# A change to a kernel

A Trainium2 kernel in raw Bass. Each change is traced through the code before it is run; then its result is given, and at the end why.

## The inputs

From the reference program:

~~~python
kernel_name = 'mk_adj_ffn_d2_adj_r2_067f51'
~~~

The reference program's inputs, by name, type and shape:

~~~text
x: float32 [2048, 256]
adj: float32 [2048, 2048]
L0_gnn_W_sa: float32 [256, 256]
L0_gnn_a_sa: float32 [1, 512]
L0_gnn_W_gcnb: float32 [256, 256]
L0_gnn_b_gcnb: float32 [256]
L0_gnn_Wa: float32 [1, 512]
L0_gnn_ba: float32 [1]
L0_gnn_Wb: float32 [1, 512]
L0_gnn_bb: float32 [1]
L0_ffn_gate_w: float32 [256, 8]
L0_ffn_gate_b: float32 [8]
L0_ffn_w1: float32 [8, 256, 1024]
L0_ffn_b1: float32 [8, 1024]
L0_ffn_w2: float32 [8, 1024, 256]
L0_ffn_b2: float32 [8, 256]
L1_gnn_W: float32 [4, 64, 64]
L1_gnn_V: float32 [4, 2, 64, 1]
L1_gnn_enc_bn_gamma: float32 [256]
L1_gnn_enc_bn_beta: float32 [256]
L1_gnn_enc_mlp_W: float32 [256, 256]
L1_gnn_enc_mlp_b: float32 [256]
L1_gnn_enc_mlp_bn_gamma: float32 [256]
L1_gnn_enc_mlp_bn_beta: float32 [256]
L1_gnn_dec_mlp_W: float32 [256, 256]
L1_gnn_dec_mlp_b: float32 [256]
L1_gnn_dec_mlp_bn_gamma: float32 [256]
L1_gnn_dec_mlp_bn_beta: float32 [256]
L1_ffn_Wg: float32 [256, 8]
L1_ffn_bg: float32 [8]
L1_ffn_W1: float32 [8, 256, 1024]
L1_ffn_b1: float32 [8, 1024]
L1_ffn_W2: float32 [8, 1024, 256]
L1_ffn_b2: float32 [8, 256]
~~~

## The kernel

This version passes the check below. Parts that the changes do not touch are left out, as marked.

~~~python
from contextlib import ExitStack
import concourse.bass as bass
from concourse import mybir
F32 = mybir.dt.float32
BF16 = mybir.dt.bfloat16
F32R = mybir.dt.float32r
I32 = mybir.dt.int32
U32 = mybir.dt.uint32
ALU = mybir.AluOpType
ACT = mybir.ActivationFunctionType
AX_X = mybir.AxisListType.X
P = 128
N = 2048
NT = N // P
D = 256
KC = D // P
E = 8
F = 1024
FT = F // P
TOP = 2
BLK = 256
BT = BLK // P
NB = (TOP * N + E * (BLK - 1)) // BLK
ST = NB * BT
# ... lines 25 to 28 left out
ds = bass.ds
# ... lines 30 to 33 left out
class Shared:
    pass
class Chain:
    def __init__(self, eng, sem):
        self.eng, self.sem, self.count = eng, sem, 0
    def did(self, ins):
        ins.then_inc(self.sem, 1)
        self.count += 1
    def settle(self):
        self.eng.wait_ge(self.sem, self.count)
    def link(self, ins):
        self.did(ins)
        self.settle()
# ... lines 47 to 51 left out
def layer_norm_vector(k, dve, chain, var_ready, std_ready, tile_ready, x_ready=None):
# ... lines 53 to 60 left out
    chain.settle()
    v.tensor_scalar(k.ln_var[:], k.ln_mv[:, :, 1], LN_EPS, None, ALU.add).then_inc(var_ready, 1)
    dve.wait_ge(std_ready, 1)
    chain.link(v.reciprocal(k.ln_rstd[:], k.ln_std[:]))
    rstd_of(chain, v, k.ln_rstd[:], k.ln_var[:], k.ln_tmp[:], None)
    for n in range(NT):
        v.tensor_scalar(k.xn[:, n, :], k.x[:, n, :], k.ln_mv[:, n, 0:1], k.ln_rstd[:, n:n + 1],
                        ALU.subtract, ALU.mult).then_inc(tile_ready, 1)
# ... lines 69 to 75 stand in the diff
            pe.wait_ge(pair_sb, q - 1)
        for c in range(KC):
            for t in range(2):
# ... lines 79 to 84 stand in the diff
        k.nc.scalar.activation(k.xnT[:, :, q * 2 * P:(q + 1) * 2 * P],
                               ps[:, q % 2, :].rearrange("p (c t) -> p c t", c=KC), ACT.Copy).then_inc(pair_sb, 1)
def phase_load(k, I):
    nc = k.nc
    RING = 4
    with ExitStack() as ctx:
        adj_rows = ctx.enter_context(nc.sbuf_tensor("adj_rows", [P, RING, N], F32))
        vec_rows = ctx.enter_context(nc.sbuf_tensor("vec_rows", [VEC_ROWS, P], F32))
# ... lines 93 to 99 left out
        ps_xn = ctx.enter_context(nc.psum_tensor("ps_xn_a", [P, 2, 512], F32))
# ... lines 101 to 105 left out
        vec_ps, vec_sb, b1_sb, b1_out = k.sem("vec_ps"), k.sem("vec_sb"), k.sem("b1_sb"), k.sem("b1_out")
        dve_done, var_ready, std_ready = k.sem("dve_done_a"), k.sem("var_a"), k.sem("std_a")
        tile_ready, pair_ps, pair_sb = k.sem("tile_a"), k.sem("pair_ps_a"), k.sem("pair_sb_a")
# ... lines 109 to 123 left out
        with nc.Block() as block:
            @block.sync
            def _(sp):
                for q in range(4):
                    sp.dma_start(k.x[:, 4 * q:4 * q + 4, :], xv[:, 4 * q:4 * q + 4, :]).then_inc(x_in[q], 16)
                def load(i, u, first):
                    if not first:
                        sp.wait_ge(adj_ps, (i - RING + 1) * GR)
                    sp.dma_start(adj_rows[:, u, :], I["adj"][ds(i * P, P), :]).then_inc(adj_in[u], 16)
# ... lines 133 to 137 left out
                sp.wait_ge(b1_sb, 2)
                sp.dma_start(k.b1_dram, b1_cols[:]).then_inc(b1_out, 16)
                sp.wait_ge(b1_out, 16)
            @block.gpsimd
            def _(pool):
# ... lines 143 to 150 left out
                g.iota(iota_i[:], pattern=[[1, P]], base=0, channel_multiplier=0).then_inc(consts, 1)
                g.iota(lane_i[:], pattern=[[1, 1]], base=1, channel_multiplier=1).then_inc(consts, 1)
                g.iota(tile_i[:], pattern=[[1, TOP * NT]], base=0, channel_multiplier=0).then_inc(consts, 1)
                g.iota(spare_i[:], pattern=[[P, ST]], base=TOP * N + 1, channel_multiplier=1).then_inc(consts, 1)
                pool.wait_ge(consts, 8)
                g.tensor_copy(k.iota[:], iota_i[:]).then_inc(consts, 1)
                g.tensor_copy(k.lane_id[:], lane_i[:]).then_inc(consts, 1)
                g.tensor_copy(k.tile_id[:].rearrange("p c n -> p (c n)"), tile_i[:]).then_inc(consts, 1)
                g.tensor_copy(k.spare[:], spare_i[:]).then_inc(consts, 1)
            @block.scalar
            def _(act):
# ... lines 162 to 164 left out
                act.dma_start(b1_rows[:, 0, :], I["L0_ffn_b1"].rearrange("e (m p) -> (e m) p", p=P)).then_inc(rows_in, 16)
                act.dma_start(b1_rows[:, 1, :], I["L1_ffn_b1"].rearrange("e (m p) -> (e m) p", p=P)).then_inc(rows_in, 16)
# ... lines 167 to 172 left out
                for l in range(2):
                    nc.scalar.activation(b1_cols[:, l, :], ps_vec[:, 128 + 64 * l:192 + 64 * l], ACT.Copy).then_inc(b1_sb, 1)
# ... lines 175 to 206 left out
            def _(dve):
                chain = Chain(dve, dve_done)
                layer_norm_vector(k, dve, chain, var_ready, std_ready, tile_ready, x_in)
                with dve.Fori(0, NT) as i:
                    for g in (1, 3):
                        dve.wait_ge(adj_ps, i * GR + g + 1)
                        nc.vector.tensor_copy(k.adjT[:, 4 * g:4 * g + 4, ds(i * P, P)],
                                              ps_adj[:, g, :].rearrange("p (j t) -> p j t", j=4)).then_inc(adj_sb_dve, 1)
# ... lines 215 to 219 left out
def phase_gnn0(k, I):
    nc = k.nc
    HALF = NT // 2
# ... lines 223 to 225 left out
    with ExitStack() as ctx:
        def sb(name, shape, dt=F32):
            return ctx.enter_context(nc.sbuf_tensor(name, shape, dt))
# ... lines 229 to 251 left out
        with ExitStack() as pctx, nc.Block() as block:
# ... lines 253 to 256 left out
            def _(dve):
# ... lines 258 to 275 left out
                for n in range(NT):
# ... lines 277 to 280 left out
                    v.tensor_tensor(conv_lo[:, n, :], ps_c[:, n % 2, 0:W], conv_hi[:, n, :].bitcast(F32), ALU.subtract).then_inc(proj_sb, 1)
# ... lines 282 to 302 left out
            def _(act):
                for n in range(NT):
                    act.wait_ge(proj_ps, n + 1)
                    nc.scalar.activation(hA[:, n, 0:D], ps_h[:, n % 2, 0:D], ACT.Copy).then_inc(proj_h, 1)
                for q in range(4):
                    act.wait_ge(left_ps, q + 1)
                    nc.scalar.activation(s_left[:, q * 512:(q + 1) * 512], ps_left[:, q, :], ACT.Copy).then_inc(left_sb, 1)
        with ExitStack() as pctx, nc.Block() as block:
            ps = pctx.enter_context(nc.psum_tensor("ps_half", [P, HALF, 512], F32))
# ... lines 312 to 336 left out
            AHEAD = RING - 1
            @block.scalar
            def _(act):
# ... lines 340 to 355 left out
                for half in range(2):
                    for j in range(NT):
# ... lines 358 to 362 left out
                        if NT - 1 - AHEAD <= j:
                            step = j - (NT - 1 - AHEAD)
# ... lines 365 to 378 left out
            def _(dve):
                v = nc.vector
                def leaky(half, j):
# ... lines 382 to 384 left out
                    v.scalar_tensor_tensor(out=ebuf[:, j % RING, :], in0=zbuf[:, j % 2, :], scalar=0.01,
                                           in1=zbuf[:, j % 2, :], op0=ALU.mult, op1=ALU.max).then_inc(leaky_ready, 1)
                def mask_edge(half, j):
                    dve.wait_ge(exp_ready, half * NT + j + 1)
                    v.tensor_tensor(ebuf[:, j % RING, :], ebuf[:, j % RING, :], k.adjT[:, j, half * HW_:(half + 1) * HW_],
                                    ALU.mult).then_inc(edge_ready, 1)
                def conv_out(half):
                    for i in range(HALF):
                        dve.wait_ge(conv_ps, half * HALF + i + 1)
                        v.tensor_tensor(b[:, i, :], ps[:, i, 0:D], k.b_gcnb[:], ALU.add)
                        v.tensor_tensor(gate[:, i, :], ps[:, i, D:W], small[:, half * HALF + i, 1:3], ALU.add).then_inc(conv_sb, 1)
# ... lines 396 to 398 left out
                def half_end(half):
                    dve.wait_ge(gate_ready, half + 1)
                    v.tensor_scalar(gate[:], gate[:], 0.5, 0.5, ALU.mult, ALU.add).then_inc(half_chain, 1)
                    dve.wait_ge(edge_used, (half + 1) * NT)
                    v.tensor_scalar(inv[:], ps[:, :, D:D + 1].rearrange("p i o -> p (i o)"), 1e-5, None, ALU.add).then_inc(half_chain, 1)
# ... lines 404 to 406 left out
                    v.tensor_tensor(inv[:], inv[:], gate[:, :, 0], ALU.mult).then_inc(half_chain, 1)
                    dve.wait_ge(half_chain, half * 4 + 4)
                    for i in range(HALF):
                        if half:
                            dve.wait_ge(x_done, (half - 1) * HALF + i + 1)
                        v.tensor_scalar(a[:, i, :], ps[:, i, 0:D], inv[:, i:i + 1], None, ALU.mult).then_inc(att_sb, 1)
                    for i in range(HALF):
                        dve.wait_ge(att_sb, HALF + half * HALF + i + 1)
                        v.scalar_tensor_tensor(out=a[:, i, :], in0=b[:, i, :], scalar=gate[:, i, 1:2], in1=a[:, i, :],
                                               op0=ALU.mult, op1=ALU.add).then_inc(mix_ready, 1)
                    for i in range(HALF):
                        dve.wait_ge(sig_ready, half * HALF + i + 1)
                        v.tensor_scalar(a[:, i, :], a[:, i, :], 0.5, 0.5, ALU.mult, ALU.add).then_inc(sum_ready, 1)
# ... lines 420 to 429 left out
            def _(pool):
                for n in range(NT):
                    pool.wait_ge(sum_ready, n + 1)
                    nc.gpsimd.tensor_tensor(k.x[:, n, :], k.x[:, n, :], a[:, n % HALF, :], ALU.add).then_inc(x_done, 1)
def block_norm(k, name):
    nc = k.nc
    with ExitStack() as ctx, nc.Block() as block:
        ps_xn = ctx.enter_context(nc.psum_tensor("ps_xn_" + name, [P, 2, 512], F32))
        dve_done, var_ready, std_ready = k.sem("dve_done_" + name), k.sem("var_" + name), k.sem("std_" + name)
        tile_ready, pair_ps, pair_sb = k.sem("tile_" + name), k.sem("pair_ps_" + name), k.sem("pair_sb_" + name)
        @block.vector
        def _(dve):
            layer_norm_vector(k, dve, Chain(dve, dve_done), var_ready, std_ready, tile_ready)
        @block.scalar
        def _(act):
            layer_norm_sqrt(k, act, var_ready, std_ready)
            transpose_xn_scalar(k, act, ps_xn, pair_ps, pair_sb)
# ... lines 447 to 453 stand in the diff
        def sb(nm, shape, dt=F32):
            return ctx.enter_context(nc.sbuf_tensor(f"{nm}_{name}", shape, dt))
        prob = sb("prob", [P, NT, E])
        stat = sb("stat", [P, NT])
        top = sb("top", [P, NT, E])
        top_i = sb("top_i", [P, NT, E], U32)
        pick = sb("pick", [P, NT, TOP])
        hot = sb("hot", [P, TOP, NT, E])
        both = sb("both", [P, NT, E])
        ahead = sb("ahead", [P, 2, NT, E])
        total = sb("total", [P, NT, E])
        blocks = sb("blocks", [P, E])
        ends = sb("ends", [P, 2, E])
# ... lines 467 to 474 stand in the diff
        holder, token_f, wrap = sb("holder", [P, ST]), sb("token_f", [P, ST]), sb("wrap", [P, ST])
        ps_i = ctx.enter_context(nc.psum_tensor("ps_i" + name, [P, 512], F32))
        expert_f = sb("expert_f", [P, NB])
        ps_l = ctx.enter_context(nc.psum_tensor("ps_l" + name, [P, 512], F32))
        ps_c = ctx.enter_context(nc.psum_tensor("ps_c" + name, [P, 2, 512], F32))
# ... lines 480 to 506 stand in the diff
                    act.wait_ge(diff_ready, 1)
                    nc.scalar.activation(k.pair_w[:, :, 1], k.pair_w[:, :, 1], ACT.Exp).then_inc(diff_exp, 1)
# ... lines 509 to 514 stand in the diff
                over_e = lambda t: t.rearrange("p (n o) -> p n o", o=1).to_broadcast([P, NT, E])
                link(v.tensor_tensor(prob[:], ps_l[:, 0:NT * E].rearrange("p (n e) -> p n e", e=E),
                                     k.gate_b[:, layer, :].rearrange("p (o e) -> p o e", o=1).to_broadcast([P, NT, E]), ALU.add))
                link(v.tensor_reduce(stat[:], prob[:], AX_X, ALU.max))
                v.tensor_tensor(prob[:], prob[:], over_e(stat[:]), ALU.subtract).then_inc(shifted, 1)
                dve.wait_ge(exped, 1)
                link(v.tensor_reduce(stat[:], prob[:], AX_X, ALU.add))
                link(v.reciprocal(stat[:], stat[:]))
                link(v.tensor_tensor(prob[:], prob[:], over_e(stat[:]), ALU.mult))
# ... lines 524 to 535 left out
                if layer == 0:
                    v.tensor_tensor(k.pair_w[:, :, 1], top[:, :, 1], top[:, :, 0], ALU.subtract).then_inc(diff_ready, 1)
# ... lines 538 to 552 left out
                    link(v.tensor_tensor(ahead[:, 1 - side, sh:NT], ahead[:, side, sh:NT], ahead[:, side, 0:NT - sh], ALU.add))
                    side = 1 - side
                link(v.tensor_scalar(expert_f[:, 0:E], k.iota[:, 0:E], float(BLK), None, ALU.mult))
                link(v.tensor_tensor(cmp8[:], ahead[:, side, NT - 1, :].rearrange("p (e o) -> p e o", o=1).to_broadcast([P, E, E]),
                                     expert_f[:, 0:E].rearrange("p (o b) -> p o b", o=1).to_broadcast([P, E, E]), ALU.is_gt))
                link(v.tensor_reduce(blocks[:], cmp8[:], AX_X, ALU.add))
                link(v.tensor_copy(ends[:, 0], blocks[:]))
                es = 0
                for sh in (1, 2, 4):
# ... lines 562 to 567 stand in the diff
                link(v.tensor_tensor(total[:], total[:], blocks[:].rearrange("p (o e) -> p o e", o=1).to_broadcast([P, NT, E]), ALU.add))
                link(v.tensor_tensor(total[:], total[:], ps_c[:, 0, 0:NT * E].rearrange("p (n e) -> p n e", e=E), ALU.add))
# ... lines 570 to 594 stand in the diff
                link(v.tensor_scalar(wrap[:], holder[:], 0.0, None, ALU.is_equal))
                link(v.tensor_tensor(wrap[:], wrap[:], k.spare[:], ALU.mult))
                chain.did(v.scalar_tensor_tensor(out=k.row_of[:], in0=wrap[:], scalar=-1.0, in1=holder[:], op0=ALU.add, op1=ALU.add))
                link(v.tensor_scalar(token_f[:], holder[:], -1.0, 0.0, ALU.add, ALU.max))
# ... lines 599 to 614 stand in the diff
    PAIRS = FT // 2
# ... lines 616 to 627 stand in the diff
        hid = sb("hid", [P, FT, BLK])
        hid_hi, hid_lo = sb("hid_hi", [P, FT, BLK], F32R), sb("hid_lo", [P, FT, BLK], F32R)
        res = sb("res", [P, 2, BT, D])
        ps_t = ctx.enter_context(nc.psum_tensor("ps_t" + name, [P, 512], F32))
# ... lines 632 to 671 stand in the diff
                    pe.wait_ge(rows_in[u], 16 * BT * (past + 1))
                    if one:
                        pe.wait_ge(rows_split, b)
                    for c in range(KC):
                        for s in range(BT):
                            ins = nc.tensor.transpose(ps_t[:, c * BLK + s * P:c * BLK + (s + 1) * P],
                                                      rows[:, u, s, c * P:(c + 1) * P], k.ident[:])
                    ins.then_inc(turned, 1)
                def products(b, u, past, one, more):
                    pe.wait_ge(rows_split, b + 1)
                    for m in range(FT):
                        if m % HC == 0:
                            pe.wait_ge(w1_split, b * 2 + m // HC + 1)
                        if one and m % 2 == 0:
                            pe.wait_ge(hid_full, (b - 1) * FT + m + 2)
# ... lines 687 to 694 left out
                    for m in range(FT):
                        if m % HC == 0:
                            pe.wait_ge(w2_split, b * 2 + m // HC + 1)
                        if m % 2 == 0:
                            pe.wait_ge(hid_split, b * PAIRS + m // 2 + 1)
                        for s in range(BT):
                            if one and m == 0:
                                pe.wait_ge(y_sb, (b - 1) * BT + s + 1)
# ... lines 703 to 715 left out
            def _(act):
                def high_w1(b, u, past, one):
                    act.wait_ge(w1_in[u], 32 * (past + 1))
                    for h in range(2):
# ... lines 720 to 722 left out
                        nc.scalar.activation(w1_hi[:, :, chunk], w1_sb[:, u, :, chunk], ACT.Copy).then_inc(w1_high, 1)
                def high_w2(b, u, past, h, one):
                    act.wait_ge(w2_in[u], 32 * (past + 1))
# ... lines 726 to 728 left out
                    nc.scalar.activation(w2_hi[:, chunk, :], w2_sb[:, u, chunk, :], ACT.Copy).then_inc(w2_high, 1)
# ... lines 730 to 734 left out
                def step(b, u, past, one, two, more=True):
                    for m in range(FT):
                        if m % 2 == 0:
                            act.wait_ge(hid_ps, b * PAIRS + m // 2 + 1)
                            if one:
                                act.wait_ge(hid_split, (b - 1) * PAIRS + m // 2 + 1)
                        nc.scalar.activation(hid[:, m, :], ps_h[:, m, :], ACT.Relu, bias=b1_sb[:, u, m:m + 1]).then_inc(hid_full, 1)
                        if m == 3:
                            high_w2(b, u, past, 1, one)
                    if more:
                        high_rows(b + 1, 1 - u, one)
                        high_w1(b + 1, 1 - u, past + u, True)
                        high_w2(b + 1, 1 - u, past + u, 0, True)
# ... lines 748 to 757 left out
            def _(dve):
                v = nc.vector
                def low_rows(b, u):
                    dve.wait_ge(rows_high, b + 1)
                    hi, lo = (t[:, u].rearrange("p c t -> p (c t)") for t in (rows_hi, rows_lo))
                    v.tensor_tensor(lo, ps_t[:], hi.bitcast(F32), ALU.subtract).then_inc(rows_split, 1)
                def low_w1(b, u, past):
                    for h in range(2):
                        dve.wait_ge(w1_high, b * 2 + h + 1)
                        chunk = slice(h * HC * P, (h + 1) * HC * P)
                        v.tensor_tensor(w1_lo[:, :, chunk], w1_sb[:, u, :, chunk], w1_hi[:, :, chunk].bitcast(F32),
                                        ALU.subtract).then_inc(w1_split, 1)
                def low_w2(b, u, h):
                    dve.wait_ge(w2_high, b * 2 + h + 1)
                    chunk = slice(h * HC, (h + 1) * HC)
                    v.tensor_tensor(w2_lo[:, chunk, :], w2_sb[:, u, chunk, :], w2_hi[:, chunk, :].bitcast(F32),
                                    ALU.subtract).then_inc(w2_split, 1)
                def step(b, u, past, one, two, more=True):
                    for q in range(PAIRS):
                        pair = slice(2 * q, 2 * q + 2)
                        dve.wait_ge(hid_full, b * FT + 2 * q + 2)
# ... lines 779 to 782 left out
                        v.tensor_tensor(hid_lo[:, pair, :], hid[:, pair, :], hid_hi[:, pair, :].bitcast(F32),
                                        ALU.subtract).then_inc(hid_split, 1)
# ... lines 785 to 790 left out
                    dve.wait_ge(w2_in[u], 32 * (past + 1))
                    dve.wait_ge(y_ps, b * 2 + 2)
                    if two:
                        dve.wait_ge(res_out[u], 16 * BT * past)
                    for s in range(BT):
                        v.tensor_tensor(res[:, u, s, :], ps_y[:, s, 0:D], b2_sb[:, u, :], ALU.add).then_inc(y_sb, 1)
# ... lines 797 to 806 left out
            def _(pool):
                def pick_tokens(b, u, two):
                    if two:
                        pool.wait_ge(turned, b - 1)
                    nc.gpsimd.tensor_copy(token_now[:, u, :], k.token_of[:, ds(b * BT, BT)]).then_inc(picked, 1)
# ... lines 812 to 815 left out
                def step(b, u, past, two, left=3):
                    pool.wait_ge(picked, b + (3 if left >= 2 else 1 + left))
                    if two:
                        pool.wait_ge(res_out[u], 16 * BT * past)
                    nc.gpsimd.tensor_copy(row_now[:, u, :], k.row_of[:, ds(b * BT, BT)]).then_inc(rows_picked, 1)
# ... lines 821 to 823 left out
                    pool.wait_ge(y_sb, (b + 1) * BT)
# ... lines 825 to 844 left out
def phase_combine(k, layer, out=None):
# ... lines 846 to 854 left out
        def _(act):
            for q in range(NT // FOUR):
                if q >= RING:
                    act.wait_ge(added, TOP * FOUR * (q - RING + 1))
                for c in range(TOP):
                    act.dma_start(got[:, q % RING, c], results[:, c, FOUR * q:FOUR * q + FOUR, :]).then_inc(fetched[q % RING], 16)
        @block.vector
        def _(dve):
            for q in range(NT // FOUR):
                dve.wait_ge(fetched[q % RING], 16 * TOP * (q // RING + 1))
                for c in range(TOP):
                    for t in range(FOUR):
                        n = FOUR * q + t
                        if c:
                            dve.wait_ge(added, TOP * FOUR * q + t + 1)
                        nc.vector.scalar_tensor_tensor(out=k.x[:, n, :], in0=got[:, q % RING, c, t, :], scalar=k.pair_w[:, n, c:c + 1],
                                                       in1=k.x[:, n, :], op0=ALU.mult, op1=ALU.add).then_inc(added, 1)
# ... lines 872 to 874 left out
            def _(sp):
                for q in range(4):
                    sp.wait_ge(added, TOP * 4 * (q + 1))
                    sp.dma_start(ov[:, 4 * q:4 * q + 4, :], k.x[:, 4 * q:4 * q + 4, :]).then_inc(stored, 16)
                sp.wait_ge(stored, 64)
def phase_gnn1_project(k, I, g):
    nc = k.nc
    with ExitStack() as ctx, nc.Block() as block:
        def sb(name, shape, dt=F32):
            return ctx.enter_context(nc.sbuf_tensor(name, shape, dt))
# ... lines 885 to 901 left out
        def _(sp):
            sp.dma_start(head_w[:], I["L1_gnn_W"].rearrange("(c g) d e -> (g d) c e", g=2)).then_inc(w_in, 16)
            for half in range(2):
                sp.dma_start(head_v[half * DH:(half + 1) * DH].rearrange("p c s e -> p c (s e)"),
                             I["L1_gnn_V"].rearrange("(c g) s e o -> g c (s e o)", g=2)[half:half + 1].to_broadcast([DH, KC, 2 * DH])).then_inc(w_in, 16)
            sp.dma_start(mlp_rows[:, 0], I["L1_gnn_enc_mlp_W"].rearrange("(c p) n -> p c n", p=P)).then_inc(w_in, 16)
            sp.dma_start(mlp_rows[:, 1], I["L1_gnn_dec_mlp_W"].rearrange("(c p) n -> p c n", p=P)).then_inc(w_in, 16)
            sp.dma_start(k.x_dram, k.x[:]).then_inc(x_away, 16)
            sp.wait_ge(x_away, 16)
        @block.gpsimd
        def _(pool):
            nc.gpsimd.memset(f1w[:], 0.0).then_inc(zeroed, 1)
            nc.gpsimd.memset(own_w[:], 0.0).then_inc(zeroed, 1)
            nc.gpsimd.memset(g.near[:, :, DH:2 * DH], 1.0).then_inc(ones_ready, 1)
            pool.wait_ge(ones_ready, 1)
# ... lines 917 to 968 left out
        def _(act):
            s = nc.scalar
            for l in range(2):
                act.wait_ge(turned, l + 1)
                s.activation(g.mlp_wT[:, l].rearrange("p c n -> p (c n)"), ps_w[:, 0, :], ACT.Copy).then_inc(turned_sb, 1)
            act.wait_ge(turned, 3)
            s.activation(g.head_wT[:].rearrange("p c n -> p (c n)"), ps_w[:, 1, 0:KC * P], ACT.Copy).then_inc(turned_sb, 1)
            for h in range(H):
                for q in range(4):
                    act.wait_ge(f1_ps, 4 * h + q + 1)
                    s.activation(g.f1[:, h, q * 512:(q + 1) * 512], ps_f[:, q, :], ACT.Copy).then_inc(f1_sb, 1)
def phase_attend(k, g, name, first):
# ... lines 981 to 990 left out
    with ExitStack() as ctx, nc.Block() as block:
        ps = ctx.enter_context(nc.psum_tensor("ps_att_" + name, [P, 2, N], F32))
# ... lines 993 to 997 left out
        def _(sp):
            with sp.Fori(0, H // 2) as hp:
                for q in range(2):
                    for j in KEPT:
                        m = nth_kept(q, j)
                        if first:
                            sp.wait_ge(edge_ready, hp * (2 * NT) + (q * NT + j + 1))
                            sp.dma_start(k.kept_dram[ds(hp * (2 * M) + m, 1)].rearrange("o p t -> p (o t)"), g.kept[:, m % 2, :]).then_inc(kept_moved[m % 2], 16)
                        else:
                            sp.wait_ge(kept_free, hp * (2 * M) + (m + 1))
                            sp.dma_start(g.kept[:, m % 2, :], k.kept_dram[ds(hp * (2 * M) + m, 1)].rearrange("o p t -> p (o t)")).then_inc(kept_moved[m % 2], 16)
            for u in range(2):
                sp.wait_ge(kept_moved[u], 16 * H * M // 2)
# ... lines 1011 to 1030 left out
        def _(pool):
            with pool.Fori(0, H // 2) as hp:
                for i, (q, j) in enumerate(steps):
                    qq, jj = steps[i - g.RING]
                    wrap = 1 if i < g.RING else 0
                    if jj in computed:
                        pool.wait_ge(edge_free, hp * (2 * C) + (nth(qq, jj) - wrap * 2 * C + 1 + g.RING))
                    else:
                        pool.wait_ge(kept_free, hp * (2 * M) + (nth_kept(qq, jj) - wrap * 2 * M + 1 + 2))
                    nc.gpsimd.tensor_copy(g.near[:, j % g.RING, 0:DH], k.xn[:, j, ds((hp * 2 + q) * DH, DH)]).then_inc(near_ready, 1)
# ... lines 1041 to 1066 left out
        def _(dve):
# ... lines 1068 to 1071 left out
            def copy_out(hp, q):
# ... lines 1073 to 1077 left out
                else:
                    chunks = lambda t, odd: t.rearrange("p (a b t) -> p a b t", b=2, t=512)[:, :, odd, :]
                    for odd in range(2):
                        ins = v.tensor_tensor(chunks(k.xnT[rows, hp, :], odd), chunks(ps[odd * DH:(odd + 1) * DH, q, :], odd),
# ... lines 1082 to 1117 left out
def phase_mlp(k, g, name, layer, pre_gamma, bias, gamma):
# ... lines 1119 to 1121 left out
    with ExitStack() as ctx, nc.Block() as block:
        stats = ctx.enter_context(nc.sbuf_tensor("stats_" + name, [P, KC, N // CH, 6], F32))
        mv = ctx.enter_context(nc.sbuf_tensor("mv_" + name, [P, KC, 2], F32))
        var = ctx.enter_context(nc.sbuf_tensor("var_" + name, [P, KC], F32))
        std = ctx.enter_context(nc.sbuf_tensor("std_" + name, [P, KC], F32))
# ... lines 1127 to 1129 left out
        ps = ctx.enter_context(nc.psum_tensor("ps_mlp_" + name, [P, KC, N], F32))
        dve_done, var_ready, std_ready = k.sem("dve_done_" + name), k.sem("var_" + name), k.sem("std_" + name)
# ... lines 1132 to 1135 left out
        past = len(pieces) if pre_elu else 0
# ... lines 1137 to 1140 left out
            def _(sp):
                sp.dma_start(k.x[:], k.x_dram).then_inc(x_back, 16)
                sp.wait_ge(x_back, 16)
        @block.vector
        def _(dve):
# ... lines 1146 to 1179 left out
            else:
# ... lines 1181 to 1183 left out
                for q, c in pieces:
                    x = part(k.xnT, q, c)
                    v.tensor_scalar(x, x, scale[:, c:c + 1], shift[:, c:c + 1], ALU.mult, ALU.add).then_inc(x_ready, 1)
# ... lines 1187 to 1195 left out
            for i in range(len(pieces)):
# ... lines 1197 to 1200 left out
                dve.wait_ge(neg_exp, past + i + 1)
# ... lines 1202 to 1213 left out
        def _(act):
# ... lines 1215 to 1219 left out
            else:
                act.wait_ge(var_ready, 1)
                s.activation(std[:], var[:], ACT.Sqrt).then_inc(std_ready, 1)
            def add_bias(i):
                q, c = pieces[i]
                act.wait_ge(mlp_ps, i + 1)
                s.activation(part(high, q, c), part(ps, q, c), ACT.Identity, bias=k.vec[:, bias + c:bias + c + 1]).then_inc(biased, 1)
            add_bias(0)
            for i, (q, c) in enumerate(pieces):
                if i + 1 < len(pieces):
                    add_bias(i + 1)
                act.wait_ge(neg_ready, past + i + 1)
                s.activation(part(low, q, c), part(low, q, c), ACT.Exp).then_inc(neg_exp, 1)
            act.wait_ge(var_ready, 1 if pre_elu else 2)
            s.activation(std[:], var[:], ACT.Sqrt).then_inc(std_ready, 1)
        @block.gpsimd
        def _(pool):
            for i, (q, c) in enumerate(pieces):
                pool.wait_ge(upper_ready, i + 1)
                y = part(high, q, c)
                nc.gpsimd.tensor_tensor(y, y, part(k.xnT, q, c), ALU.add).then_inc(sum_ready, 1)
        @block.tensor
        def _(pe):
            for q, c in pieces:
                pe.wait_ge(x_ready, KC * (q + 1))
                for kc in range(KC):
                    ins = nc.tensor.matmul(part(ps, q, c), g.mlp_wT[:, layer, kc, c * P:(c + 1) * P], part(k.xnT, q, kc),
                                           start=(kc == 0), stop=(kc == KC - 1))
                ins.then_inc(mlp_ps, 1)
def phase_back(k, g):
    nc = k.nc
    with ExitStack() as ctx, nc.Block() as block:
        ps = ctx.enter_context(nc.psum_tensor("ps_back", [P, 4, 512], F32))
        back_ps, back_sb = k.sem("back_ps"), k.sem("back_sb")
        @block.tensor
        def _(pe):
            for n in range(NT):
                if n >= 4:
                    pe.wait_ge(back_sb, n - 3)
                for c in range(KC):
                    ins = nc.tensor.matmul(ps[:, n % 4, c * P:(c + 1) * P], k.xnT[:, c, n * P:(n + 1) * P], g.head_wT[:, c, :],
                                           start=True, stop=True)
                ins.then_inc(back_ps, 1)
        @block.scalar
        def _(act):
            for n in range(NT):
                act.wait_ge(back_ps, n + 1)
                nc.scalar.activation(k.xn[:, n, :], ps[:, n % 4, 0:D], ACT.Copy).then_inc(back_sb, 1)
def phase_residual(k):
    nc = k.nc
    with ExitStack() as ctx, nc.Block() as block:
        ps = ctx.enter_context(nc.psum_tensor("ps_res", [P, 4, 512], F32))
        res_ps, res_sb = k.sem("res_ps"), k.sem("res_sb")
        @block.tensor
        def _(pe):
            for n in range(NT):
                if n >= 4:
                    pe.wait_ge(res_sb, n - 3)
                for c in range(KC):
                    ins = nc.tensor.transpose(ps[:, n % 4, c * P:(c + 1) * P], k.xnT[:, c, n * P:(n + 1) * P], k.ident[:])
                ins.then_inc(res_ps, 1)
        @block.vector
        def _(dve):
            for n in range(NT):
                dve.wait_ge(res_ps, n + 1)
                nc.vector.tensor_tensor(k.x[:, n, :], k.x[:, n, :], ps[:, n % 4, 0:D], ALU.add).then_inc(res_sb, 1)
def gnn1(k, I):
    nc = k.nc
    with ExitStack() as ctx:
        def sb(name, shape, dt=F32):
            return ctx.enter_context(nc.sbuf_tensor(name, shape, dt))
# ... lines 1291 to 1310 left out
def build(nc, I, out, stop=99):
    with ExitStack() as ctx:
        def sb(name, shape, dt=F32):
            return ctx.enter_context(nc.sbuf_tensor(name, shape, dt))
# ... lines 1315 to 1323 left out
        k.sem = new_sem
        k.xn_dram = nc.dram_tensor("xn_dram", [N, D], F32).ap()
        k.results = nc.dram_tensor("results", [TOP * N + NB * BLK, D], F32).ap()
        k.b1_dram = nc.dram_tensor("b1_dram", [P, 2, E * FT], F32).ap()
        k.x = sb("x", [P, NT, D])
        k.xn = sb("xn", [P, NT, D])
        k.xnT = sb("xnT", [P, KC, N])
        k.adjT = sb("adjT", [P, NT, N], BF16)
        k.ident, k.ones, k.before = sb("ident", [P, P]), sb("ones", [P, P]), sb("before", [P, P])
        k.iota = sb("iota", [P, P])
        k.lane_id, k.tile_id, k.spare = sb("lane_id", [P, 1]), sb("tile_id", [P, TOP, NT]), sb("spare", [P, ST])
        k.vec = sb("vec", [P, VEC_ROWS])
        k.gate_w, k.gate_b = sb("gate_w", [P, 2, KC, E]), sb("gate_b", [P, 2, E])
        k.ln_stats, k.ln_mv = sb("ln_stats", [P, NT, 6]), sb("ln_mv", [P, NT, 2])
        k.ln_var, k.ln_std, k.ln_rstd, k.ln_tmp = (sb(n, [P, NT]) for n in ("ln_var", "ln_std", "ln_rstd", "ln_tmp"))
        k.pair_w = sb("pair_w", [P, NT, TOP])
# ... lines 1340 to 1345 stand in the diff
            k.b_gcnb = gctx.enter_context(nc.sbuf_tensor("b_gcnb", [P, D], F32))
            k.type_bias = gctx.enter_context(nc.sbuf_tensor("type_bias", [P, 2], F32))
            phase_load(k, I)
# ... lines 1349 to 1358 stand in the diff
        if stop > 5:
# ... lines 1360 to 1368 stand in the diff
          "L1_gnn_enc_bn_gamma", "L1_gnn_enc_bn_beta", "L1_gnn_enc_mlp_W", "L1_gnn_enc_mlp_b", "L1_gnn_enc_mlp_bn_gamma",
          "L1_gnn_enc_mlp_bn_beta", "L1_gnn_dec_mlp_W", "L1_gnn_dec_mlp_b", "L1_gnn_dec_mlp_bn_gamma", "L1_gnn_dec_mlp_bn_beta",
          "L1_ffn_Wg", "L1_ffn_bg", "L1_ffn_W1", "L1_ffn_b1", "L1_ffn_W2", "L1_ffn_b2"]
def kernel(**inputs):
    import numpy as np
    import concourse.bacc as bacc
    from concourse.bass_utils import run_bass_kernel_spmd
    nc = bacc.Bacc("TRN2", target_bir_lowering=False, num_devices=1)
# ... lines 1377 to 1385 left out
~~~

## The check

Each version is built for the chip and then run in the instruction-level simulator with its race detector on. The run must end, and the outputs must be finite and agree with the reference within bounds. A version can fail by a data race, a semaphore race, a deadlock, NaN or inf, wrong values, a read of memory that it has not written, or a refusal by the build. The simulator fills memory that was never written with NaN and refuses most reads of bytes that still belong to an earlier tile.

## Change 1, to the kernel above

~~~diff
--- before.py
+++ after.py
@@ -69,7 +69,7 @@
 def layer_norm_sqrt(k, act, var_ready, std_ready):
     act.wait_ge(var_ready, 1)
     k.nc.scalar.activation(k.ln_std[:], k.ln_var[:], ACT.Sqrt).then_inc(std_ready, 1)
-def transpose_xn_tensor(k, pe, ps, tile_ready, pair_ps, pair_sb):
+def transpose_xn_tensor(k, pe, ps, tile_ready, pair_ps, pair_sb, use=None):
     for q in range(NT // 2):
         pe.wait_ge(tile_ready, 2 * q + 2)
         if q >= 2:
@@ -79,6 +79,8 @@
                 ins = k.nc.tensor.transpose(ps[:, q % 2, c * 2 * P + t * P:c * 2 * P + (t + 1) * P],
                                             k.xn[:, 2 * q + t, c * P:(c + 1) * P], k.ident[:])
         ins.then_inc(pair_ps, 1)
+        if use is not None and q:
+            use(q - 1)
 def transpose_xn_scalar(k, act, ps, pair_ps, pair_sb):
     for q in range(NT // 2):
         act.wait_ge(pair_ps, q + 1)
@@ -447,7 +449,32 @@
         @block.tensor
         def _(pe):
             transpose_xn_tensor(k, pe, ps_xn, tile_ready, pair_ps, pair_sb)
-def phase_route(k, layer):
+def expert_weights(k, layer, I):
+    name = f"x{layer}"
+    w = Shared()
+    w.first, w.second, w.b2 = ((I["L0_ffn_w1"], I["L0_ffn_w2"], I["L0_ffn_b2"]) if layer == 0 else
+                               (I["L1_ffn_W1"], I["L1_ffn_W2"], I["L1_ffn_b2"]))
+    w.layer = layer
+    w.w1_sb = k.xn[:].rearrange("p (u c m) d -> p u c (m d)", u=2, c=KC)
+    w.w2_sb = k.xnT[:].rearrange("p u (m d) -> p u m d", d=D)
+    w.w1_in = [k.sem(f"w1_in{u}_{name}") for u in range(2)]
+    w.w2_in = [k.sem(f"w2_in{u}_{name}") for u in range(2)]
+    return w
+def load_expert(k, w, sp, b, u, before_w1=None, before_b1=None, before_w2=None, before_b2=None):
+    e = sp.value_load(k.expert[0:1, ds(b, 1)], min_val=0, max_val=E - 1)
+    if before_w1:
+        sp.wait_ge(*before_w1)
+    sp.dma_start(w.w1_sb[:, u], w.first[ds(e, 1)].rearrange("o (c p) f -> p (o c) f", p=P)).then_inc(w.w1_in[u], 16)
+    if before_b1:
+        sp.wait_ge(*before_b1)
+    sp.dma_start(k.b1_sb[:, u, :], k.b1_dram[:, w.layer, ds(e * FT, FT)]).then_inc(w.w1_in[u], 16)
+    if before_w2:
+        sp.wait_ge(*before_w2)
+    sp.dma_start(w.w2_sb[:, u], w.second[ds(e, 1)].rearrange("o (m p) d -> p (o m) d", p=P)).then_inc(w.w2_in[u], 16)
+    if before_b2:
+        sp.wait_ge(*before_b2)
+    sp.dma_start(k.b2_sb[:, u, :], w.b2[ds(e, 1), :].to_broadcast([P, D])).then_inc(w.w2_in[u], 16)
+def phase_route(k, layer, w):
     nc = k.nc
     name = f"r{layer}"
     with ExitStack() as ctx:
@@ -467,8 +494,7 @@
         cmp8 = sb("cmp8", [P, E, E])
         cmpb = sb("cmpb", [P, NB, E])
         slot_f, place = sb("slot_f", [P, TOP, NT]), sb("place", [P, TOP, NT])
-        step_f = sb("step_f", [P, ST + 1])
-        reach = sb("reach", [P, TOP, NT, ST + 1])
+        tile = sb("tile", [P, TOP, NT])
         at_tile = sb("at_tile", [P, TOP, NT, ST])
         tile_hot = sb("tile_hot", [P, TOP, NT, 2, ST], BF16)
         lane_hot = sb("lane_hot", [P, TOP, NT, P], BF16)
@@ -480,27 +506,39 @@
         logit_ps, shifted, exped = k.sem("logit_ps_" + name), k.sem("shifted_" + name), k.sem("exped_" + name)
         hot_ready, count_ps, diff_ready, diff_exp = (k.sem(s + name) for s in ("hot_", "count_ps_", "diff_", "diff_exp_"))
         dve_done, lanes_ready, holder_ps = k.sem("dve_done_" + name), k.sem("lanes_" + name), k.sem("holder_ps_" + name)
-        xn_out = k.sem("xn_out_" + name)
+        xn_out, place_ready, lanes_pool, expert_ready = (k.sem(s + name) for s in ("xn_out_", "place_", "lanes_pool_", "expert_"))
+        ln_done, var_ready, std_ready = k.sem("ln_done_" + name), k.sem("var_" + name), k.sem("std_" + name)
+        tile_ready, pair_ps, pair_sb = k.sem("tile_" + name), k.sem("pair_ps_" + name), k.sem("pair_sb_" + name)
+        ps_xn = ctx.enter_context(nc.psum_tensor("ps_xn_" + name, [P, 2, 512], F32))
         flat = lambda t: t.rearrange("p n e -> p (n e)")
+        def lanes_of(engine, c):
+            return engine.tensor_tensor(lane_hot[:, c], place[:, c, :].rearrange("p (n o) -> p n o", o=1).to_broadcast([P, NT, P]),
+                                        k.iota[:].rearrange("p (o t) -> p o t", o=1).to_broadcast([P, NT, P]), ALU.is_equal)
         with nc.Block() as block:
             @block.tensor
             def _(pe):
-                for n in range(NT):
-                    for c in range(KC):
-                        ins = nc.tensor.matmul(ps_l[:, n * E:(n + 1) * E], k.xnT[:, c, n * P:(n + 1) * P],
-                                               k.gate_w[:, layer, c, :], start=(c == 0), stop=(c == KC - 1))
-                ins.then_inc(logit_ps, 1)
+                def logits(q):
+                    pe.wait_ge(pair_sb, q + 1)
+                    for n in (2 * q, 2 * q + 1):
+                        for c in range(KC):
+                            ins = nc.tensor.matmul(ps_l[:, n * E:(n + 1) * E], k.xnT[:, c, n * P:(n + 1) * P],
+                                                   k.gate_w[:, layer, c, :], start=(c == 0), stop=(c == KC - 1))
+                    return ins
+                transpose_xn_tensor(k, pe, ps_xn, tile_ready, pair_ps, pair_sb, logits)
+                logits(NT // 2 - 1).then_inc(logit_ps, 1)
                 pe.wait_ge(hot_ready, 1)
                 nc.tensor.matmul(ps_c[:, 0, 0:NT * E], k.before[:], flat(both[:]), start=True, stop=True)
                 nc.tensor.matmul(ps_c[:, 1, 0:NT * E], k.ones[:], flat(both[:]), start=True, stop=True).then_inc(count_ps, 1)
                 for c in range(TOP):
-                    pe.wait_ge(lanes_ready, c + 1)
+                    pe.wait_ge(lanes_pool if c else lanes_ready, 1)
                     for n in range(NT):
                         ins = nc.tensor.matmul(ps_i[:, 0:2 * ST], lane_hot[:, c, n, :], tile_hot[:, c, n].rearrange("p h t -> p (h t)"),
                                                start=(c == 0 and n == 0), stop=(c == TOP - 1 and n == NT - 1))
                 ins.then_inc(holder_ps, 1)
             @block.scalar
             def _(act):
+                layer_norm_sqrt(k, act, var_ready, std_ready)
+                transpose_xn_scalar(k, act, ps_xn, pair_ps, pair_sb)
                 act.wait_ge(shifted, 1)
                 nc.scalar.activation(flat(prob[:]), flat(prob[:]), ACT.Exp).then_inc(exped, 1)
                 if layer == 0:
@@ -509,6 +547,7 @@
             @block.vector
             def _(dve):
                 v = nc.vector
+                layer_norm_vector(k, dve, Chain(dve, ln_done), var_ready, std_ready, tile_ready)
                 chain = Chain(dve, dve_done)
                 link = chain.link
                 dve.wait_ge(logit_ps, 1)
@@ -562,6 +601,11 @@
                     chain.did(v.tensor_copy(ends[:, 1 - es, 0:sh], ends[:, es, 0:sh]))
                     link(v.tensor_tensor(ends[:, 1 - es, sh:E], ends[:, es, sh:E], ends[:, es, 0:E - sh], ALU.add))
                     es = 1 - es
+                link(v.tensor_tensor(cmpb[:], k.iota[:, 0:NB].rearrange("p (b o) -> p b o", o=1).to_broadcast([P, NB, E]),
+                                     ends[:, es].rearrange("p (o e) -> p o e", o=1).to_broadcast([P, NB, E]), ALU.is_ge))
+                link(v.tensor_reduce(expert_f[:], cmpb[:], AX_X, ALU.add))
+                link(v.tensor_scalar(expert_f[:], expert_f[:], float(E - 1), None, ALU.min))
+                v.tensor_copy(k.expert[:], expert_f[:]).then_inc(expert_ready, 1)
                 link(v.tensor_tensor(blocks[:], ends[:, es], blocks[:], ALU.subtract))
                 link(v.tensor_scalar(blocks[:], blocks[:], float(BLK), None, ALU.mult))
                 link(v.tensor_tensor(total[:], ahead[:, side], total[:], ALU.subtract))
@@ -570,25 +614,17 @@
                 for c in range(TOP):
                     link(v.tensor_tensor(hot[:, c], hot[:, c], total[:], ALU.mult))
                     link(v.tensor_reduce(slot_f[:, c, :], hot[:, c], AX_X, ALU.add))
-                chain.did(v.tensor_scalar(step_f[:], k.iota[:, 0:ST + 1], float(P), None, ALU.mult))
-                chain.settle()
+                link(v.tensor_scalar(tile[:], slot_f[:], 1.0 / P, -(P - 1) / (2.0 * P), ALU.mult, ALU.add))
+                link(v.tensor_scalar(tile[:], tile[:], float(2 ** 23), None, ALU.add))
+                link(v.tensor_scalar(tile[:], tile[:], -float(2 ** 23), None, ALU.add))
+                v.scalar_tensor_tensor(out=place[:], in0=tile[:], scalar=-float(P), in1=slot_f[:], op0=ALU.mult, op1=ALU.add).then_inc(place_ready, 1)
                 over = lambda t, n: t.rearrange("p c (n o) -> p c n o", o=1).to_broadcast([P, TOP, NT, n])
-                link(v.tensor_tensor(reach[:], over(slot_f[:], ST + 1),
-                                     step_f[:].rearrange("p (c n t) -> p c n t", c=1, n=1).to_broadcast([P, TOP, NT, ST + 1]), ALU.is_ge))
-                chain.did(v.tensor_tensor(at_tile[:], reach[:, :, :, 0:ST], reach[:, :, :, 1:ST + 1], ALU.subtract))
-                link(v.tensor_reduce(place[:], reach[:], AX_X, ALU.add))
+                link(v.tensor_tensor(at_tile[:], over(tile[:], ST),
+                                     k.iota[:, 0:ST].rearrange("p (c n t) -> p c n t", c=1, n=1).to_broadcast([P, TOP, NT, ST]), ALU.is_equal))
                 chain.did(v.tensor_scalar(tile_hot[:, :, :, 0, :], at_tile[:], k.lane_id[:, 0:1], None, ALU.mult))
-                chain.did(v.tensor_tensor(tile_hot[:, :, :, 1, :], at_tile[:], over(k.tile_id[:], ST), ALU.mult))
-                link(v.tensor_scalar(place[:], place[:], -float(P), float(P), ALU.mult, ALU.add))
-                link(v.tensor_tensor(place[:], place[:], slot_f[:], ALU.add))
-                for c in range(TOP):
-                    v.tensor_tensor(lane_hot[:, c], place[:, c, :].rearrange("p (n o) -> p n o", o=1).to_broadcast([P, NT, P]),
-                                    k.iota[:].rearrange("p (o t) -> p o t", o=1).to_broadcast([P, NT, P]), ALU.is_equal).then_inc(lanes_ready, 1)
-                link(v.tensor_tensor(cmpb[:], k.iota[:, 0:NB].rearrange("p (b o) -> p b o", o=1).to_broadcast([P, NB, E]),
-                                     ends[:, es].rearrange("p (o e) -> p o e", o=1).to_broadcast([P, NB, E]), ALU.is_ge))
-                link(v.tensor_reduce(expert_f[:], cmpb[:], AX_X, ALU.add))
-                link(v.tensor_scalar(expert_f[:], expert_f[:], float(E - 1), None, ALU.min))
-                link(v.tensor_copy(k.expert[:], expert_f[:]))
+                link(v.tensor_tensor(tile_hot[:, :, :, 1, :], at_tile[:], over(k.tile_id[:], ST), ALU.mult))
+                dve.wait_ge(place_ready, 1)
+                lanes_of(v, 0).then_inc(lanes_ready, 1)
                 dve.wait_ge(holder_ps, 1)
                 link(v.tensor_copy(token_f[:], ps_i[:, 0:ST]))
                 link(v.scalar_tensor_tensor(out=holder[:], in0=ps_i[:, ST:2 * ST], scalar=float(P), in1=token_f[:], op0=ALU.mult, op1=ALU.add))
@@ -599,16 +635,27 @@
                 link(v.tensor_scalar(wrap[:], token_f[:], float(N), -float(N), ALU.is_ge, ALU.mult))
                 link(v.tensor_tensor(token_f[:], token_f[:], wrap[:], ALU.add))
                 link(v.tensor_copy(k.token_of[:], token_f[:]))
+            @block.gpsimd
+            def _(pool):
+                pool.wait_ge(place_ready, 1)
+                lanes_of(nc.gpsimd, 1).then_inc(lanes_pool, 1)
             @block.sync
             def _(sp):
-                sp.dma_start(k.xn_dram.rearrange("(n p) d -> p n d", p=P), k.xn[:]).then_inc(xn_out, 16)
-                sp.wait_ge(xn_out, 16)
+                xd = k.xn_dram.rearrange("(n p) d -> p n d", p=P)
+                for q in range(4):
+                    sp.wait_ge(tile_ready, 4 * q + 4)
+                    sp.dma_start(xd[:, 4 * q:4 * q + 4, :], k.xn[:, 4 * q:4 * q + 4, :]).then_inc(xn_out, 16)
+                sp.wait_ge(xn_out, 64)
+                sp.wait_ge(logit_ps, 1)
+                sp.wait_ge(expert_ready, 1)
+                for b in range(2):
+                    load_expert(k, w, sp, b, b)
 def split_products(nc, out, w_parts, x_parts, start, stop):
     (w_hi, w_lo), (x_hi, x_lo) = w_parts, x_parts
     nc.tensor.matmul(out, w_hi, x_hi, start=start, stop=False)
     nc.tensor.matmul(out, w_hi, x_lo, start=False, stop=False)
     return nc.tensor.matmul(out, w_lo, x_hi, start=False, stop=stop)
-def phase_experts(k, layer, w1, w2, b2):
+def phase_experts(k, layer, w):
     nc = k.nc
     name = f"x{layer}"
     HC = FT // 2
@@ -616,12 +663,9 @@
     with ExitStack() as ctx:
         def sb(nm, shape, dt=F32):
             return ctx.enter_context(nc.sbuf_tensor(f"{nm}_{name}", shape, dt))
-        w1_sb = k.xn[:].rearrange("p (u c m) d -> p u c (m d)", u=2, c=KC)
-        w2_sb = k.xnT[:].rearrange("p u (m d) -> p u m d", d=D)
+        w1_sb, w2_sb, w1_in, w2_in, b1_sb, b2_sb = w.w1_sb, w.w2_sb, w.w1_in, w.w2_in, k.b1_sb, k.b2_sb
         w1_hi, w1_lo = sb("w1_hi", [P, KC, F], F32R), sb("w1_lo", [P, KC, F], F32R)
         w2_hi, w2_lo = sb("w2_hi", [P, FT, D], F32R), sb("w2_lo", [P, FT, D], F32R)
-        b1_sb = sb("b1", [P, 2, FT])
-        b2_sb = sb("b2", [P, 2, D])
         rows = sb("rows", [P, 2, BT, D])
         token_now, row_now = sb("token_now", [P, 2, BT], I32), sb("row_now", [P, 2, BT], I32)
         rows_hi, rows_lo = sb("rows_hi", [P, 2, KC, BLK], F32R), sb("rows_lo", [P, 2, KC, BLK], F32R)
@@ -632,40 +676,21 @@
         ps_h = ctx.enter_context(nc.psum_tensor("ps_h" + name, [P, FT, BLK], F32))
         ps_y = ctx.enter_context(nc.psum_tensor("ps_y" + name, [P, BT, 512], F32))
         rows_in = [k.sem(f"rows_in{u}_{name}") for u in range(2)]
-        w1_in = [k.sem(f"w1_in{u}_{name}") for u in range(2)]
-        w2_in = [k.sem(f"w2_in{u}_{name}") for u in range(2)]
         res_out = [k.sem(f"res_out{u}_{name}") for u in range(2)]
         turned, rows_high, rows_split = (k.sem(s + name) for s in ("turned_", "rows_high_", "rows_split_"))
         w1_high, w1_split, w2_high, w2_split = (k.sem(s + name) for s in ("w1_high_", "w1_split_", "w2_high_", "w2_split_"))
         hid_ps, hid_full, hid_high, hid_split = (k.sem(s + name) for s in ("hid_ps_", "hid_full_", "hid_high_", "hid_split_"))
         y_ps, y_sb = k.sem("y_ps_" + name), k.sem("y_sb_" + name)
         picked, rows_picked = k.sem("picked_" + name), k.sem("rows_picked_" + name)
-        def run(step, eng):
-            step(0, 0, 0, False, False)
-            step(1, 1, 0, True, False)
-            with eng.Fori(1, NB // 2) as g:
-                step(g * 2, 0, g, True, True)
-                step(g * 2 + 1, 1, g, True, True)
-            if NB % 2:
-                step(NB - 1, 0, NB // 2, True, True)
         with nc.Block() as block:
             @block.sync
             def _(sp):
-                def step(b, u, past, one, two):
-                    e = sp.value_load(k.expert[0:1, ds(b, 1)], min_val=0, max_val=E - 1)
-                    if two:
-                        sp.wait_ge(w1_split, (b - 1) * 2)
-                    sp.dma_start(w1_sb[:, u], w1[ds(e, 1)].rearrange("o (c p) f -> p (o c) f", p=P)).then_inc(w1_in[u], 16)
-                    if two:
-                        sp.wait_ge(hid_full, (b - 1) * FT)
-                    sp.dma_start(b1_sb[:, u, :], k.b1_dram[:, layer, ds(e * FT, FT)]).then_inc(w1_in[u], 16)
-                    if two:
-                        sp.wait_ge(w2_split, (b - 1) * 2)
-                    sp.dma_start(w2_sb[:, u], w2[ds(e, 1)].rearrange("o (m p) d -> p (o m) d", p=P)).then_inc(w2_in[u], 16)
-                    if two:
-                        sp.wait_ge(y_sb, (b - 1) * BT)
-                    sp.dma_start(b2_sb[:, u, :], b2[ds(e, 1), :].to_broadcast([P, D])).then_inc(w2_in[u], 16)
-                run(step, sp)
+                def step(b, u):
+                    load_expert(k, w, sp, b, u, (w1_split, (b - 1) * 2), (hid_full, (b - 1) * FT), (w2_split, (b - 1) * 2), (y_sb, (b - 1) * BT))
+                with sp.Fori(1, NB // 2) as g:
+                    step(g * 2, 0)
+                    step(g * 2 + 1, 1)
+                step(NB - 1, 0)
             @block.tensor
             def _(pe):
                 def turn(b, u, past, one):
@@ -1340,6 +1365,7 @@
         k.token_of = sb("token_of", [P, ST], I32)
         k.row_of = sb("row_of", [P, ST], I32)
         k.expert = sb("expert", [P, NB], I32)
+        k.b1_sb, k.b2_sb = sb("b1_sb", [P, 2, FT]), sb("b2_sb", [P, 2, D])
         with ExitStack() as gctx:
             k.w_cat = gctx.enter_context(nc.sbuf_tensor("w_cat", [P, KC, 2 * D + 6], F32))
             k.a_sa = gctx.enter_context(nc.sbuf_tensor("a_sa", [P, 2 * D], F32))
@@ -1349,10 +1375,10 @@
             if stop > 1:
                 phase_gnn0(k, I)
         if stop > 2:
-            block_norm(k, "n1")
-            phase_route(k, 0)
+            weights = expert_weights(k, 0, I)
+            phase_route(k, 0, weights)
         if stop > 3:
-            phase_experts(k, 0, I["L0_ffn_w1"], I["L0_ffn_w2"], I["L0_ffn_b2"])
+            phase_experts(k, 0, weights)
         if stop > 4:
             phase_combine(k, 0)
             clear_sems()
@@ -1360,9 +1386,9 @@
             block_norm(k, "n2")
             gnn1(k, I)
         if stop > 6:
-            block_norm(k, "n3")
-            phase_route(k, 1)
-            phase_experts(k, 1, I["L1_ffn_W1"], I["L1_ffn_W2"], I["L1_ffn_b2"])
+            weights = expert_weights(k, 1, I)
+            phase_route(k, 1, weights)
+            phase_experts(k, 1, weights)
             phase_combine(k, 1, out)
 INPUTS = ["x", "adj", "L0_gnn_W_sa", "L0_gnn_a_sa", "L0_gnn_W_gcnb", "L0_gnn_b_gcnb", "L0_gnn_Wa", "L0_gnn_ba", "L0_gnn_Wb", "L0_gnn_bb",
           "L0_ffn_gate_w", "L0_ffn_gate_b", "L0_ffn_w1", "L0_ffn_b1", "L0_ffn_w2", "L0_ffn_b2", "L1_gnn_W", "L1_gnn_V",
~~~

### Trace

1. Hunks in order.
- `transpose_xn_tensor` gains `use`, called after pair q with q-1.
- `expert_weights` and `load_expert` are new: `w1_sb` lies over `k.xn`, `w2_sb` over `k.xnT`, with semaphores `w1_in`, `w2_in` and buffers `k.b1_sb`, `k.b2_sb`.
- `step_f` and `reach` go; `tile` [P, 2, 16] arrives.
- Route absorbs the layer norm: six norm semaphores, `place_ready`, `lanes_pool`, `expert_ready`, PSUM `ps_xn`, and interleaved logits.
- ACT and DVE gain the norm parts.
- `k.expert` is computed earlier.
- Tile and lane arithmetic is replaced by a rounding with 2^23.
- GpSimd builds `lane_hot[:, 1]`.
- SP stores `xn` in quarters and loads the experts of blocks 0 and 1.
- `phase_experts` starts its SP loads at block 2.
- `build` allocates the bias buffers and drops two `block_norm` calls.

2. Transposes and logits: can PE, ACT and DVE block each other? At q=0 PE needs `tile_ready` 2 and raises `pair_ps` to 1; ACT copies and raises `pair_sb` to 1. At q=1 PE transposes into bank 1, then `logits(0)` waits for `pair_sb` 1. At q=4 it waits for `pair_sb` 3 (bank 0 free after pair 2), transposes, and `logits(3)` waits for 4. At q=7 it runs `logits(6)`, and the last call waits for 8. ACT reaches its copies after `layer_norm_sqrt`, which needs only DVE's `var_ready`. DVE waits for `logit_ps` only after all 16 `tile_ready` increments. No cycle.

3. PSUM: `ps_i` 1, `ps_l` 1, `ps_c` 2 and `ps_xn` 2 give 6 of 8 banks. Each transpose pair fills 2 × 256 = 512 fp32, one bank. In `ps_l` each tile's c=0 and c=1 matmuls are adjacent. The Trainium skill's PSUM page says a first matmul clears the bits of the bank, not its data, so finished columns of `ps_l` stay.

4. Do the loads overwrite live `k.xn` or `k.xnT`? SP waits for `tile_ready` 16 before its last quarter, then `sp.wait_ge(xn_out, 64)` (4 × 16), then `sp.wait_ge(logit_ps, 1)`. The last logits follow `pair_sb` 8, hence every transpose read of `xn` and every ACT write of `xnT`; the final matmul follows the other matmuls in PE order. Writers and readers are all past.

5. Is `k.expert` written before `value_load`? `v.tensor_copy(k.expert[:], expert_f[:]).then_inc(expert_ready, 1)` meets `sp.wait_ge(expert_ready, 1)`. Its sources `ends`, `cmpb` and `expert_f` come through `link`. The ordering holds.

6. Loads left in flight when route ends: `w1_in[u]` reaches 32 from w1 and b1, `w2_in[u]` 32 from w2 and b2. ACT waits for `32 * (past + 1)` before reading either weight, and DVE waits for `w2_in[u]` before `b2_sb`. The remaining SP steps: NB = 6136 // 256 = 23, `Fori(1, 11)` covers b = 2..21, then `step(22, 0)`. At b=2 the waits are `w1_split` 2, `hid_full` 8, `w2_split` 2, `y_sb` 2, the old counts. The destinations are persistent tensors, so freed route buffers are not targets.

7. Names and space: the tensor `tile_r0` and the semaphore `tile_r0` share a string, but `hot` already does so as tensor and semaphore `hot_r0`. Route loses 6016 + 188 bytes per partition and gains 128; the persistent growth is 64 + 2048 bytes, which also lies under the gnn phases. Their allocations are left out, so that total cannot be formed.

8. GpSimd's operand set is `lane_hot`, `place` and `k.iota`, all in SBUF, so its lack of a PSUM port is not touched. `place_ready` comes from the DVE write of `place`. PE waits for `lanes_pool` for c=1, after `lanes_ready`, which follows the linked `tile_hot` writes. Nothing races.

9. Now the values. The old code gave tile = floor(slot/128) and place = slot - 128·floor(slot/128). The new first line computes slot/128 - 127/256. With slot = 128k + r that is k + (2r - 127)/256, which lies within 127/256 of k. Does adding 2^23 and subtracting it round to k? For k = 5, r = 0: 4.50390625 + 8388608 lies above 2^23, where fp32 spacing is 1, so it becomes 8388613 and returns 5. For k = 45, r = 127 the result is 45. For k = 1, r = 0: 0.50390625 rounds to 1. These are right.

10. For k = 0, r = 0 the value is -0.49609375, and the sum is 8388607.50390625, below 2^23. There fp32 spacing is 0.5, not 1. The nearest value is 8388607.5, and `link(v.tensor_scalar(tile[:], tile[:], -float(2 ** 23), ...))` returns -0.5. The two steps are separate instructions storing to the F32 `tile`, so the rounding happens. The boundary is -0.25: r = 31 gives -65/256 and hence -0.5; r = 32 gives -63/256 and hence 0. Slots 0 to 31 therefore get tile -0.5.

11. Are slots 0 to 31 used? Part of the slot construction is left out. The replaced comparison took steps from 0, with lanes slot mod 128, and blocks hold exactly 256 slots, so slots count from 0: a one-based slot 256 would fall into the next expert's block. Empty experts get no blocks, so the first nonempty expert starts at slot 0. At least one of these slots is occupied, and all 32 if that expert has 32 pairs.

12. Consequence: `at_tile` compares -0.5 with integers 0..45 and is zero throughout, so both halves of `tile_hot` are zero for that pair. `place` becomes 64 + slot, a wrong lane, but it multiplies zeros. The holder at slots 0..31 is therefore 0, `wrap` becomes 1, and `row_of` is a spare row, TOP·N or above. `token_f` clamps to 0, so the indices stay legal and the experts run.

13. The affected pairs' own rows in `results`, below 4096, then receive no write: each such row was to come from the holder of its slot. `phase_combine` fetches those rows in layer 0, before any earlier layer could have filled them. `results` is a fresh DRAM tensor, and no printed line initialises it. Memory never written holds NaN.

14. Ranking: the loads over `xn` and `xnT` close by `xn_out`, `logit_ps` and `expert_ready`; the unseen space total is only a small risk. The rounding below 2^23 is independent of schedule and drops pairs in layer 0. The forecast is NaN arriving through `results` in the first combine. Finite wrong values would need `results` to hold finite data.

Verdict before the run: it produces NaN or inf (chance of passing: 4 in 100).

### Result

The version was refused by the build.

~~~text
AssertionError: tensor_tensor on nc.gpsimd: is_equal with in0 dt.float32, in1 dt.float32 and out dt.bfloat16 has no Pool-engine datapath: with a floating-point out the Pool engine runs only pow, or add, subtract and mult on floating-point inputs (neuron-cc: NCC_IBIR766 "the Pool engine only supports pow/add/subtract/mult for float TensorTensor", or NCC_IXCG966 / NCC_IXCG083 when in0 is a 32- or 64-bit integer); use nc.vector.tensor_tensor
  line 1379, in build: phase_route(k, 0, weights)
  line 638, in phase_route: @block.gpsimd
  line 641, in _: lanes_of(nc.gpsimd, 1).then_inc(lanes_pool, 1)
  line 515, in lanes_of: return engine.tensor_tensor(lane_hot[:, c], place[:, c, :].rearrange("p (n o) -> p n o", o=1).to_broadcast([P, NT, P]),
~~~

## Trying a fix

The build refuses `is_equal` on `nc.gpsimd`: `in0` is float32 (`place`), `in1` float32 (`k.iota`), and `lane_hot` is bfloat16. For `tensor_tensor` with a floating-point out, as the message puts it, Pool runs only pow, or add, subtract and mult on floating-point inputs. The change set this off with `lanes_of(nc.gpsimd, 1)`. The comparison has to run on an engine that has it; `lanes_of(v, 0)` already uses the vector engine, so c=1 belongs there, and PE must then wait for `lanes_ready` c + 1. Only that Pool line and its semaphore are withdrawn. Behind the refusal stands the rounding fault of steps 9 and 10: slots 0 to 31 return tile -0.5. The bias must keep every sum between 2^23 and 2^24, where fp32 spacing is 1; 3 * 2^22 does so from slot 0 upward.

~~~diff
--- before.py
+++ after.py
@@ -507,5 +507,5 @@
         hot_ready, count_ps, diff_ready, diff_exp = (k.sem(s + name) for s in ("hot_", "count_ps_", "diff_", "diff_exp_"))
         dve_done, lanes_ready, holder_ps = k.sem("dve_done_" + name), k.sem("lanes_" + name), k.sem("holder_ps_" + name)
-        xn_out, place_ready, lanes_pool, expert_ready = (k.sem(s + name) for s in ("xn_out_", "place_", "lanes_pool_", "expert_"))
+        xn_out, place_ready, expert_ready = (k.sem(s + name) for s in ("xn_out_", "place_", "expert_"))
         ln_done, var_ready, std_ready = k.sem("ln_done_" + name), k.sem("var_" + name), k.sem("std_" + name)
         tile_ready, pair_ps, pair_sb = k.sem("tile_" + name), k.sem("pair_ps_" + name), k.sem("pair_sb_" + name)
@@ -531,5 +531,5 @@
                 nc.tensor.matmul(ps_c[:, 1, 0:NT * E], k.ones[:], flat(both[:]), start=True, stop=True).then_inc(count_ps, 1)
                 for c in range(TOP):
-                    pe.wait_ge(lanes_pool if c else lanes_ready, 1)
+                    pe.wait_ge(lanes_ready, c + 1)
                     for n in range(NT):
                         ins = nc.tensor.matmul(ps_i[:, 0:2 * ST], lane_hot[:, c, n, :], tile_hot[:, c, n].rearrange("p h t -> p (h t)"),
@@ -616,6 +616,6 @@
                     link(v.tensor_reduce(slot_f[:, c, :], hot[:, c], AX_X, ALU.add))
                 link(v.tensor_scalar(tile[:], slot_f[:], 1.0 / P, -(P - 1) / (2.0 * P), ALU.mult, ALU.add))
-                link(v.tensor_scalar(tile[:], tile[:], float(2 ** 23), None, ALU.add))
-                link(v.tensor_scalar(tile[:], tile[:], -float(2 ** 23), None, ALU.add))
+                link(v.tensor_scalar(tile[:], tile[:], float(3 * 2 ** 22), None, ALU.add))
+                link(v.tensor_scalar(tile[:], tile[:], -float(3 * 2 ** 22), None, ALU.add))
                 v.scalar_tensor_tensor(out=place[:], in0=tile[:], scalar=-float(P), in1=slot_f[:], op0=ALU.mult, op1=ALU.add).then_inc(place_ready, 1)
                 over = lambda t, n: t.rearrange("p c (n o) -> p c n o", o=1).to_broadcast([P, TOP, NT, n])
@@ -625,5 +625,6 @@
                 link(v.tensor_tensor(tile_hot[:, :, :, 1, :], at_tile[:], over(k.tile_id[:], ST), ALU.mult))
                 dve.wait_ge(place_ready, 1)
-                lanes_of(v, 0).then_inc(lanes_ready, 1)
+                for c in range(TOP):
+                    lanes_of(v, c).then_inc(lanes_ready, 1)
                 dve.wait_ge(holder_ps, 1)
                 link(v.tensor_copy(token_f[:], ps_i[:, 0:ST]))
@@ -636,8 +637,4 @@
                 link(v.tensor_tensor(token_f[:], token_f[:], wrap[:], ALU.add))
                 link(v.tensor_copy(k.token_of[:], token_f[:]))
-            @block.gpsimd
-            def _(pool):
-                pool.wait_ge(place_ready, 1)
-                lanes_of(nc.gpsimd, 1).then_inc(lanes_pool, 1)
             @block.sync
             def _(sp):
~~~

Both lane masks now come from the vector engine, which ran the same comparison before the change, and `lanes_ready` rises once per `c`, matching PE's waits for 1 and 2. With bias 12582912, slot 0 gives 12582911.504, which rounds to 12582912 and returns tile 0; larger slots round to their own tile. No semaphore or buffer is added. What remains is the unseen SBUF total and the loads that cross from the route block into the experts block; both look likely to hold. Chance of passing: 86 in 100.

The patched version passed the check.

The pass confirms that DVE accepts both comparisons and that the wait counts and space hold; the patched version was not run on a chip. It cures the refusal but gives up the Pool overlap. "Only that Pool line and its semaphore are withdrawn" is too narrow: the whole `@block.gpsimd` of `phase_route` goes, `pool.wait_ge(place_ready, 1)` included. The bias 3 * 2^22 rests on arithmetic; no run tested it alone. That slots 0 to 31 are in use rests partly on slot lines that are left out of the print.

## Why change 1 failed

What an engine may run depends on the operation and the dtypes together; this rule comes from the message, and the builder applies it while emitting the instruction, before any simulation. Before the change these lines were safe because both comparisons were issued as `v.tensor_tensor`, and Pool had no block in `phase_route`.

A second rule, which the refused version never came to test, is fp32 spacing: adding and subtracting a constant rounds to integers only while the sum stays where spacing is 1.

On a chip. The build refuses this version, so no program exists and nothing reaches a chip.

The trace in hindsight. Step 8 is where the refusal was missed. It checked the memory of `lane_hot`, `place` and `k.iota`, noted that Pool touches no PSUM, and closed with "Nothing races". It never tested the operation with its dtypes against the engine, although `ALU.is_equal`, the F32 inputs and the BF16 output were all printed.

The arithmetic of steps 9 and 10 holds, but the failing version was never simulated, so the NaN of step 13 was not seen. Step 14 ranked it first because a refusal of the Pool instruction was not considered.

To carry over. When a change moves an elementwise instruction to GpSimd, check its ALU operation with the input and output dtypes against what that engine runs, as well as its memory and semaphores: here a comparison with a floating-point output was refused, though no fault had been found in its memory or its waits.
